# A change to a kernel

A Trainium2 kernel in Tile for eight cores. Each change is traced through the code before it is run; then its result is given, and at the end why.

## The inputs

From the reference program:

~~~python
kernel_name = 'mk_sandwich_d1_jaxref_r2_9a5a61'
~~~

The reference program's inputs, by name, type and shape, before any split over the cores:

~~~text
L0_attn_x: bfloat16 [2, 4096, 512]
L0_attn_w_qkv: bfloat16 [1536, 512]
L0_attn_w_proj: bfloat16 [512, 512]
L0_attn_b_proj: bfloat16 [512]
L0_ffn_Wq: bfloat16 [512, 512]
L0_ffn_Wk: bfloat16 [512, 512]
L0_ffn_Wv: bfloat16 [512, 512]
L0_ffn_Wqa: bfloat16 [512, 64]
L0_ffn_Wqb: bfloat16 [64, 512]
L0_ffn_Wka: bfloat16 [512, 64]
L0_ffn_Wkb: bfloat16 [64, 512]
L0_ffn_Wg1a: bfloat16 [512, 16]
L0_ffn_Wg1b: bfloat16 [16, 512]
L0_ffn_bg1: bfloat16 [512]
L0_ffn_Wg2a: bfloat16 [512, 16]
L0_ffn_Wg2b: bfloat16 [16, 512]
L0_ffn_bg2: bfloat16 [512]
L0_ffn_We: bfloat16 [512, 4]
L0_ffn_Wga: bfloat16 [512, 64]
L0_ffn_Wgb: bfloat16 [64, 512]
L0_ffn_norm_w: bfloat16 [64]
L0_ffn_Wo: bfloat16 [512, 512]
~~~

## The kernel

This version passes the check below.

~~~python
from concourse import mybir, bass
import concourse.tile as tile
from concourse.libnrt import get_dma_mask_from_physical, logical_to_physical_core_id
F = mybir.ActivationFunctionType
A = mybir.AluOpType
X = mybir.AxisListType
f32 = mybir.dt.float32
bf = mybir.dt.bfloat16
NCH = 8
P = 128
D = 512
GROUPS = [list(range(8))]
LN_EPS = 1e-5
ATT_EPS = 1.1920928955078125e-07
P_ATT = "L0_attn_"
P_FFN = "L0_ffn_"
def input_shard_spec():
    return {"L0_attn_x": ("core_a", ("core_b", "hbm"), None)}
def kernel(tc, ins, outs):
    nc = tc.nc
    v, s, g, pe, sy = nc.vector, nc.scalar, nc.gpsimd, nc.tensor, nc.sync
    out = outs[0]
    pid = nc.vector.partition_id()
    def order(prev, cur):
        if prev is not None:
            tc.add_manual_dep(
                cur.ins,
                prev.ins.name,
                mybir.DependencyInfo(mybir.DependencyClass.NoSync, mybir.DependencyReason.DATA),
                reason="psum group order",
            )
        return cur
    with tc.sbuf_pool(name="const", bufs=1) as cp, \
            tc.sbuf_pool(name="work", bufs=4) as wp, \
            tc.psum_pool(name="pmm", bufs=6) as pm, \
            tc.psum_pool(name="pacc", bufs=1) as pa:
        def mm(shape=(P, 512), dt=f32):
            return pm.tile(list(shape), dt, tag="mm", name="mm")
        def pipe(fn, n, lag=1, live=()):
            live, i, step = list(live), len(live), 0
            while live or i < n:
                if i < n and step % lag == 0:
                    live.append(fn(i))
                    i += 1
                step += 1
                keep = []
                for t in live:
                    try:
                        next(t)
                        keep.append(t)
                    except StopIteration:
                        pass
                live = keep
        def send_to(cc, sem, src_ap, dst_of, targets, acquire):
            for arm in tc.SwitchCoreId([mybir.EngineType.Pool], n=128):
                rank = arm.logical % 8
                def phys(r):
                    return logical_to_physical_core_id(arm.logical - rank + r) % 128
                for t in targets(rank):
                    cc.remote_dma(dst_of(rank), src_ap, remote_sem=sem, pid=phys(t) % 8, routing_id=arm.pa.rid,
                                  dma_engine_mask=get_dma_mask_from_physical(phys(rank), phys(t)))
                if not targets(rank):
                    cc.wait_entry_barrier(synchronizes=[])
                total = sum(bin(get_dma_mask_from_physical(phys(r), phys(rank))).count("1") for r in range(8) if rank in targets(r))
                if total:
                    cc.wait_inc(sem, total, acquire=acquire)
        early = tc.sbuf_pool(name="early", bufs=1)
        er = early.__enter__()
        xs = cp.tile([P, NCH, D], bf, name="xs")
        xv = ins["L0_attn_x"][0].rearrange("(c p) d -> p c d", p=P)
        wraw = er.tile([P, 16, D], bf, name="wraw")
        wqkv = ins["L0_attn_w_qkv"].rearrange("(o p) d -> p o d", p=P)
        def xload(i):
            sy.dma_start(out=xs[:, 2 * i:2 * i + 2, :], in_=xv[:, 2 * i:2 * i + 2, :])
        xload(0)
        sy.dma_start(out=wraw[:, 4:8, :], in_=wqkv[:, 4:8, :])
        sy.dma_start(out=wraw[:, 8:12, :], in_=wqkv[:, 8:12, :])
        for i in range(1, 4):
            xload(i)
        sy.dma_start(out=wraw[:, 0:4, :], in_=wqkv[:, 0:4, :])
        sy.dma_start(out=wraw[:, 12:16, :], in_=ins["L0_attn_w_proj"].rearrange("(o p) d -> p o d", p=P))
        def wload(name):
            t = cp.tile([P, 4, D], bf, name="w_" + name)
            sy.dma_start(out=t[:], in_=ins[P_FFN + name].rearrange("(k p) d -> p k d", p=P))
            return t
        wsm = cp.tile([P, 4, 260], bf, name="wsm")
        v.memset(wsm[:], 0.0)
        with nc.allow_non_contiguous_dma(reason="small weights"):
            for nm, c0, w in (("Wqa", 0, 64), ("Wka", 64, 64), ("Wga", 128, 64), ("Wg1a", 192, 16), ("Wg2a", 224, 16), ("We", 256, 4)):
                sy.dma_start(out=wsm[:, :, c0:c0 + w], in_=ins[P_FFN + nm].rearrange("(k p) d -> p k d", p=P))
        xT = cp.tile([P, 4, NCH * P], bf, name="xT")
        for c in range(2, NCH):
            sy.dma_start_transpose(out=xT[:, :, c * P:(c + 1) * P], in_=xs[:, c, :])
        wb = cp.tile([P, 5, D], bf, name="wb")
        v.memset(wb[:], 0.0)
        wbq, wbk, wbg, wbz1, wbz2 = [wb[:, i, :] for i in range(5)]
        sy.dma_start(out=wb[0:64, 0, :], in_=ins[P_FFN + "Wqb"][:])
        sy.dma_start(out=wb[64:128, 1, :], in_=ins[P_FFN + "Wkb"][:])
        sy.dma_start(out=wb[0:64, 2, :], in_=ins[P_FFN + "Wgb"][:])
        sy.dma_start(out=wb[64:80, 3, :], in_=ins[P_FFN + "Wg1b"][:])
        sy.dma_start(out=wb[80:81, 3, :], in_=ins[P_FFN + "bg1"][:].unsqueeze(0))
        sy.dma_start(out=wb[96:112, 4, :], in_=ins[P_FFN + "Wg2b"][:])
        sy.dma_start(out=wb[112:113, 4, :], in_=ins[P_FFN + "bg2"][:].unsqueeze(0))
        bpc = cp.tile([P, 4], bf, name="bpc")
        with nc.allow_non_contiguous_dma(reason="bias column"):
            sy.dma_start(out=bpc[:], in_=ins["L0_attn_b_proj"].rearrange("(k p) -> p k", p=P))
        bpr = cp.tile([1, D], bf, name="bpr")
        sy.dma_start(out=bpr[:], in_=ins["L0_attn_b_proj"][:].unsqueeze(0))
        nw = cp.tile([P, 1], bf, name="nw")
        sy.dma_start(out=nw[0:64, :], in_=ins[P_FFN + "norm_w"][:].unsqueeze(1))
        sy.dma_start(out=nw[64:128, :], in_=ins[P_FFN + "norm_w"][:].unsqueeze(1))
        wkv = cp.tile([P, 2, 4, D], bf, name="wkv")
        wq = wload("Wq")
        wo = wload("Wo")
        for i, nm in enumerate(("Wk", "Wv")):
            sy.dma_start(out=wkv[:, i], in_=ins[P_FFN + nm].rearrange("(k p) d -> p k d", p=P))
        ident = cp.tile([P, P], bf, name="ident")
        lmask = cp.tile([P, P], bf, name="lmask")
        tm = cp.tile([P, P], bf, name="tm")
        g.memset(ident[:], 1.0)
        g.affine_select(ident[:], ident[:], pattern=[[-1, P]], compare_op=A.is_equal, fill=0.0, base=0, channel_multiplier=1)
        g.memset(lmask[:], 1.0)
        g.affine_select(lmask[:], lmask[:], pattern=[[1, P]], compare_op=A.is_ge, fill=0.0, base=0, channel_multiplier=-1)
        g.memset(tm[:, 0:64], 1.0 / 16)
        g.affine_select(tm[:, 0:64], tm[:, 0:64], pattern=[[-1, 64]], compare_op=A.is_ge, fill=0.0, base=-1, channel_multiplier=1)
        g.memset(tm[64:128, 0:64], 0.0)
        g.memset(tm[:, 64:128], -1.0 / 16)
        g.affine_select(tm[:, 64:128], tm[:, 64:128], pattern=[[1, 64]], compare_op=A.is_ge, fill=0.0, base=64, channel_multiplier=-1)
        g.memset(tm[0:64, 64:128], 0.0)
        indh = cp.tile([P, 2], bf, name="indh")
        g.memset(indh[:], 0.0)
        g.memset(indh[0:64, 0:1], -1.0 / 16)
        g.memset(indh[64:128, 1:2], -1.0 / 16)
        bmask = cp.tile([P, 4], bf, name="bmask")
        g.memset(bmask[:], 0.0)
        for q in range(4):
            g.memset(bmask[32 * q:32 * q + 32, q:q + 1], 1.0)
        ones1 = cp.tile([1, P], bf, name="ones1")
        g.memset(ones1[:], 1.0)
        onesb = cp.tile([P, P], bf, name="onesb")
        v.memset(onesb[:], 1.0)
        selrow = cp.tile([P, P], bf, name="selrow")
        v.memset(selrow[:], 0.0)
        v.memset(selrow[0:1, 80:81], 1.0)
        v.memset(selrow[0:1, 112:113], 1.0)
        eps = cp.tile([P, 1], f32, name="eps")
        v.memset(eps[:], LN_EPS)
        hpow = cp.tile([P, 16], f32, name="hpow")
        v.memset(hpow[:, 0:8], -0.5)
        v.memset(hpow[:, 8:16], 0.5)
        def rsqrt(dst, var, n, scale=1.0, inv=None, pool=True):
            t = wp.tile([P, 8], f32, tag="rs_t", name="rs_t", bufs=8)
            if pool:
                v.tensor_scalar(t[:, 0:n], var, LN_EPS, None, op0=A.add)
                g.tensor_tensor(dst, t[:, 0:n], hpow[:, 0:n], op=A.pow)
                if inv is not None:
                    g.tensor_tensor(inv, t[:, 0:n], hpow[:, 8:8 + n], op=A.pow)
                return
            act(t[:, 0:n], var, F.Ln, bias=eps[:], scale=float(scale))
            act(dst, t[:, 0:n], F.Exp, scale=-0.5)
        def ln_stats(src, rs, pool=True):
            st = wp.tile([P, 6], f32, tag="ln_st", name="ln_st", bufs=8)
            mv = wp.tile([P, 2], f32, tag="ln_mv", name="ln_mv", bufs=8)
            v.bn_stats(st[:], src)
            v.bn_aggr(mv[:], st[:])
            rsqrt(rs, mv[:, 1:2], 1, pool=pool)
            return mv
        jk = er.tile([P, 4, D], bf, name="jk")
        wmean = er.tile([P, 12], f32, name="wmean")
        first = {}
        def centre(blk):
            for o in range(4):
                r = blk * 4 + o
                if blk == 0:
                    order(first["kk"], v.tensor_scalar(jk[:, o, :], wraw[:, r, :], 1.0 / D, 0.0, op0=A.mult, op1=A.add, accum_out=wmean[:, r:r + 1]))
                elif o < 3:
                    v.tensor_scalar(jk[:, o, :], wraw[:, r, :], 1.0 / D, 0.0, op0=A.mult, op1=A.add, accum_out=wmean[:, r:r + 1])
                else:
                    s.activation(jk[:, o, :], wraw[:, r, :], F.Copy, scale=1.0 / D, accum_out=wmean[:, r:r + 1])
            for o in range(4):
                r = blk * 4 + o
                v.tensor_scalar(wraw[:, r, :], wraw[:, r, :], wmean[:, r:r + 1], None, op0=A.subtract)
        wT = er.tile([P, 4, 2048], bf, name="wT")
        cnt = [0]
        def evac(o_, i_):
            cnt[0] += 1
            if cnt[0] % 2:
                s.copy(o_, i_)
            else:
                first["ev"] = v.tensor_copy(o_, i_)
        def wtrans(blk):
            for i in range(4):
                pt = mm((P, 512), bf)
                for o in range(4):
                    pe.transpose(pt[:, o * P:(o + 1) * P], wraw[:, blk * 4 + o, i * P:(i + 1) * P], ident[:])
                evac(wT[:, i, blk * 512:(blk + 1) * 512], pt[:])
        def transpose4(dst, src):
            pt = mm((P, 4, P), bf)
            for i in range(4):
                pe.transpose(pt[:, i, :], src[:, i * P:(i + 1) * P], ident[:])
            s.copy(dst, pt[:])
        cx0 = pa.tile([P, 2, 256], f32, tag="acc0", name="cx0")
        cx1 = pa.tile([P, 2, 256], f32, tag="acc1", name="cx1")
        cx = [cx0, cx1]
        vx_t = []
        for i in range(4):
            vx = er.tile([P, 4, 129], bf, name=f"vx{i}")
            g.memset(vx[:, :, 128:129], 1.0)
            vx_t.append(vx)
        sdA = cp.tile([P, NCH], f32, name="sdA")
        def x_stats(c):
            st = wp.tile([P, 6], f32, tag="ln_st", name="ln_st", bufs=8)
            mv = wp.tile([P, 2], f32, tag="ln_mv", name="ln_mv", bufs=8)
            rs = wp.tile([P, 1], f32, tag="ln_rs", name="ln_rs", bufs=8)
            order(first.get("ev"), v.bn_stats(st[:], xs[:, c, :]))
            v.bn_aggr(mv[:], st[:])
            rsqrt(rs[:], mv[:, 1:2], 1, inv=sdA[:, c:c + 1])
            return rs
        rs_first = []
        for c in range(2):
            transpose4(xT[:, :, c * P:(c + 1) * P], xs[:, c, :])
            rs_first.append(x_stats(c))
        for blk in (1, 2):
            centre(blk)
            wtrans(blk)
        prev = [None, None]
        lgA = cp.tile([P, NCH, 4], f32, name="lgA")
        def l1a(c):
            ts = slice(c * P, (c + 1) * P)
            if c > 1:
                rs = x_stats(c)
            else:
                rs = rs_first[c]
            if c == 3:
                centre(0)
                for o in range(4):
                    sy.dma_start_transpose(out=wT[:, :, o * P:(o + 1) * P], in_=wraw[:, o, :])
            yield
            yield
            kp = mm()
            for i in range(4):
                pe.matmul(kp[:], lhsT=xT[:, i, ts], rhs=wT[:, i, 512:1024], start=i == 0, stop=i == 3)
            kk = er.tile([P, D], bf, tag="kk", name="kk", bufs=4)
            kki = v.tensor_scalar(kk[:], kp[:], 0.0, rs[:], op0=A.max, op1=A.mult)
            first.setdefault("kk", kki)
            vp = mm()
            for i in range(4):
                pe.matmul(vp[:], lhsT=xT[:, i, ts], rhs=wT[:, i, 1024:1536], start=i == 0, stop=i == 3)
            vx = vx_t[c % 4]
            s.activation(vx[:, :, 0:128], vp[:].rearrange("p (a b) -> p a b", a=4), F.Copy, scale=rs[:])
            ep = mm((P, 4))
            for i in range(4):
                pe.matmul(ep[:], lhsT=xT[:, i, ts], rhs=wsm[:, i, 256:260], start=i == 0, stop=i == 3)
            v.tensor_copy(lgA[:, c, :], ep[:])
            yield
            for gi in range(4):
                m = pe.matmul(cx[gi // 2][:, gi % 2, 0:129], lhsT=kk[:, gi * P:(gi + 1) * P], rhs=vx[:, gi, :],
                              start=(c == 0 and gi % 2 == 0), stop=(c == NCH - 1), skip_group_check=True)
                prev[gi // 2] = order(prev[gi // 2], m)
            yield
        pipe(l1a, NCH, 1)
        w2p = mm((P, 7, 4))
        for cb in range(4):
            for ob_ in range(4):
                pe.matmul(w2p[:, cb, :], lhsT=wraw[:, 12 + ob_, cb * P:(cb + 1) * P], rhs=wsm[:, ob_, 256:260], start=ob_ == 0, stop=ob_ == 3)
        for i in range(4):
            pe.matmul(w2p[:, 4, :], lhsT=onesb[:], rhs=wsm[:, i, 256:260], start=i == 0, stop=i == 3)
        for i in range(4):
            pe.matmul(w2p[0:1, 5, :], lhsT=bpc[:, i:i + 1], rhs=wsm[:, i, 256:260], start=i == 0, stop=i == 3)
        w2f = cp.tile([P, 4, 4], f32, name="w2f")
        w2 = cp.tile([P, 4, 8], bf, name="w2")
        v.tensor_copy(w2f[:], w2p[:, 0:4, :])
        w2c = cp.tile([P, 4, 4], f32, name="w2c")
        swe = cp.tile([P, 4], f32, name="swe")
        v.tensor_copy(swe[:], w2p[:, 4, :])
        bwf = cp.tile([1, 4], f32, name="bwf")
        bw = cp.tile([1, 8], bf, name="bw")
        v.tensor_copy(bwf[:], w2p[0:1, 5, :])
        bwc = cp.tile([1, 4], f32, name="bwc")
        csend = cp.tile([P, 4, 33], bf, name="csend")
        for b in range(2):
            for q in range(4):
                v.tensor_copy(csend[32 * q:32 * q + 32, 2 * b:2 * b + 2, 0:32], cx[b][32 * q:32 * q + 32, :, 32 * q:32 * q + 32])
            v.tensor_copy(csend[:, 2 * b:2 * b + 2, 32:33], cx[b][:, :, 128:129])
        call = er.tile([P, 8, 132], bf, name="call")
        with tc.collective(replica_groups=GROUPS, shared_outs=[call[:]], sems=1) as cc:
            (recv,) = cc.sems
            inc = cc.remote_dma_broadcast_einops(call[:], csend[:].rearrange("p a b -> p (a b)"), remote_sem=recv, repeat="R p f -> S p R f")
            cc.wait_inc(recv, inc, acquire=[call[:]])
        nc.scalar.preload_act_table_set("softplus_and_others")
        qT = er.tile([P, 4, NCH * P], bf, name="qT")
        def qproj(h, gi):
            ts = slice(h * 512, (h + 1) * 512)
            qp = mm()
            for i in range(4):
                pe.matmul(qp[:], lhsT=wT[:, i, gi * P:(gi + 1) * P], rhs=xT[:, i, ts], start=i == 0, stop=i == 3)
            s.activation(qT[:, gi, ts], qp[:], F.Relu)
        wpm = er.tile([P, 4], f32, name="wpm")
        for i in range(4):
            pt = mm((P, 512), bf)
            for o in range(4):
                pe.transpose(pt[:, o * P:(o + 1) * P], wraw[:, 12 + o, i * P:(i + 1) * P], ident[:])
            s.activation(wT[:, i, 1536:2048], pt[:], F.Copy, accum_out=wpm[:, i:i + 1])
        s.activation(wpm[:], wpm[:], F.Copy, scale=-1.0 / D)
        for i in range(4):
            s.activation(wT[:, i, 1536:2048], wT[:, i, 1536:2048], F.Identity, bias=wpm[:, i:i + 1])
        bpm = er.tile([1, 1], f32, name="bpm")
        v.tensor_reduce(out=bpm[:], in_=bpr[:], op=A.add, axis=X.X)
        v.tensor_scalar(bpm[:], bpm[:], -1.0 / D, None, op0=A.mult)
        v.tensor_scalar(bpr[:], bpr[:], bpm[:], None, op0=A.add)
        for gi in range(4):
            qproj(0, gi)
        v.tensor_scalar(wq[:], wq[:], 0.125, None, op0=A.mult)
        v.tensor_scalar(wbq, wbq, 0.125, None, op0=A.mult)
        v.tensor_scalar(sdA[:], sdA[:], ATT_EPS, None, op0=A.mult)
        nwf = cp.tile([P, 1], f32, name="nwf")
        v.tensor_copy(nwf[:], nw[:])
        womean = er.tile([P, 4], f32, name="womean")
        for i in range(4):
            v.tensor_scalar(jk[:, i, :], wo[:, i, :], 1.0 / D, 0.0, op0=A.mult, op1=A.add, accum_out=womean[:, i:i + 1])
        for i in range(4):
            v.tensor_scalar(wo[:, i, :], wo[:, i, :], womean[:, i:i + 1], nwf[:], op0=A.subtract, op1=A.mult)
        with tc.high_priority():
            csum = cp.tile([P, 132], f32, name="csum")
            half = (pid // 4) * (4 * 132)
            v.tensor_reduce(out=csum[:], in_=call[:].rearrange("p r f -> p (r f)")[:, bass.ds(half, 528)].rearrange("p (r f) -> p f r", r=4), op=A.add, axis=X.X)
            bd = cp.tile([P, 4, 4, 33], bf, name="bd")
            for gi in range(4):
                v.tensor_tensor(bd[:, gi], csum[:].rearrange("p (a b) -> p a b", a=4)[:, gi:gi + 1, :].to_broadcast([P, 4, 33]),
                                bmask[:].unsqueeze(2).to_broadcast([P, 4, 33]), op=A.mult)
        g.tensor_tensor(w2c[:], wpm[:].unsqueeze(2).to_broadcast([P, 4, 4]), swe[:].unsqueeze(1).to_broadcast([P, 4, 4]), op=A.mult)
        g.tensor_tensor(w2f[:], w2f[:], w2c[:], op=A.add)
        g.tensor_copy(w2[:, :, 0:4], w2f[:])
        g.tensor_tensor(w2[:, :, 4:8], w2f[:], w2[:, :, 0:4], op=A.subtract)
        g.tensor_scalar(bwc[:], swe[0:1, :], bpm[:], None, op0=A.mult)
        g.tensor_tensor(bwf[:], bwf[:], bwc[:], op=A.add)
        g.tensor_copy(bw[:, 0:4], bwf[:])
        g.tensor_tensor(bw[:, 4:8], bwf[:], bw[:, 0:4], op=A.subtract)
        x1 = xs
        x3T = xT
        abs_ = cp.tile([P, 2, NCH * P], bf, name="abs")
        lgB = cp.tile([P, NCH, 8], f32, name="lgB")
        rs2 = cp.tile([P, NCH], f32, name="rs2")
        rs3 = cp.tile([P, NCH], f32, name="rs3")
        nbm = cp.tile([P, NCH], f32, name="nbm")
        sp1a = cp.tile([P, NCH, D], bf, name="sp1a")
        sp2a = cp.tile([P, NCH, D], bf, name="sp2a")
        sp1, sp2, tabl = [], [], []
        pre = None
        def act(*a_, **k_):
            return order(pre, s.activation(*a_, **k_))
        def l1b(c):
            ts = slice(c * P, (c + 1) * P)
            at = er.tile([P, D], bf, tag="at", name="at", bufs=4)
            for b in range(2):
                op = mm((P, 8, 33))
                for j in range(2):
                    gi = 2 * b + j
                    pe.matmul(op[:, 4 * j:4 * j + 4, :], lhsT=qT[:, gi, ts], rhs=bd[:, gi].rearrange("p a b -> p (a b)"), start=True, stop=True)
                z = wp.tile([P, 8], f32, tag="z", name="z")
                v.tensor_scalar(z[:], op[:, :, 32], sdA[:, c:c + 1], None, op0=A.add)
                v.reciprocal(z[:], z[:])
                v.tensor_tensor(at[:, b * 256:(b + 1) * 256].rearrange("p (a b) -> p a b", a=8), op[:, :, 0:32],
                                z[:].unsqueeze(2).to_broadcast([P, 8, 32]), op=A.mult)
            yield
            if c < 4:
                qproj(1, c)
            aT = er.tile([P, 4, P], bf, tag="aT", name="aT", bufs=8)
            transpose4(aT[:], at)
            yield
            yp = pa.tile([P, 512], f32, tag=f"acc{c % 2}", name="yp")
            pe.matmul(yp[:], lhsT=ones1[:], rhs=bpr[:], start=True, stop=False)
            for i in range(4):
                pe.matmul(yp[:], lhsT=aT[:, i, :], rhs=wT[:, i, 1536:2048], start=False, stop=i == 3)
            ssq = wp.tile([P, 1], f32, tag="ssq", name="ssq", bufs=8)
            sq2 = er.tile([P, D], bf, tag="yn", name="sq2", bufs=2)
            s.activation(sq2[:], yp[:], F.Square, accum_out=ssq[:])
            v.tensor_scalar(ssq[:], ssq[:], 1.0 / D, LN_EPS, op0=A.mult, op1=A.add)
            g.tensor_tensor(rs2[:, c:c + 1], ssq[:], hpow[:, 0:1], op=A.pow)
            yield
            v.scalar_tensor_tensor(x1[:, c, :], in0=yp[:], scalar=rs2[:, c:c + 1], in1=xs[:, c, :], op0=A.mult, op1=A.add)
            yield
            mv = ln_stats(x1[:, c, :], rs3[:, c:c + 1])
            v.tensor_scalar(nbm[:, c:c + 1], mv[:, 0:1], -1.0, None, op0=A.mult)
            xn = er.tile([P, D], bf, tag="kk", name="xn", bufs=4)
            v.tensor_scalar(xn[:], x1[:, c, :], mv[:, 0:1], rs3[:, c:c + 1], op0=A.subtract, op1=A.mult)
            yield
            transpose4(x3T[:, :, ts], xn)
            yield
            lp = mm((P, 264))
            pv = order(None, pe.matmul(lp[:, 256:264], lhsT=ones1[:], rhs=bw[:], start=True, stop=False, skip_group_check=True))
            for i in range(4):
                pv = order(pv, pe.matmul(lp[:, 256:264], lhsT=aT[:, i, :], rhs=w2[:, i, :], start=False, stop=i == 3, skip_group_check=True))
            for m_ in range(2):
                for i in range(4):
                    pv = order(pv, pe.matmul(lp[:, m_ * P:(m_ + 1) * P], lhsT=wsm[:, i, m_ * P:(m_ + 1) * P], rhs=x3T[:, i, ts], start=False, stop=(i == 3 and m_ == 0), skip_group_check=True))
            pv = order(pv, pe.matmul(lp[:, P:2 * P], lhsT=selrow[:], rhs=onesb[:], start=False, stop=True, skip_group_check=True))
            s.copy(abs_[:, :, ts], lp[:, 0:256].rearrange("p (a b) -> p a b", a=2))
            v.tensor_copy(lgB[:, c, :], lp[:, 256:264])
            yield
            for (lst, w_, nm) in ((sp1, wbz1, sp1a), (sp2, wbz2, sp2a)):
                zp = mm()
                pe.matmul(zp[:], lhsT=abs_[:, 1, ts], rhs=w_, start=True, stop=True)
                spt = nm[:, c, :]
                tabl.append(s.activation(spt, zp[:], F.Softplus, scale=-1.0))
                lst.append(spt)
            yield
        pipe(l1b, NCH, 1)
        abT = abs_[:, 0, :]
        smT = abs_[:, 1, :]
        early.__exit__(None, None, None)
        late = tc.sbuf_pool(name="late", bufs=1, reuse_waits="tile")
        dp = late.__enter__()
        ev0 = dp.tile([P, 8 * D], bf, name="ev0")
        g.memset(ev0[:, 0:3900], 0.0)
        g.memset(ev0[:, 0:3900].rearrange("p (a b) -> p a b", a=3)[:, :, 1280:1300], 1.0)
        f1 = tc.sbuf_pool(name="f1", bufs=1, reuse_waits="tile")
        fp = f1.__enter__()
        wk, wv = wkv[:, 0], wkv[:, 1]
        pre = nc.scalar.preload_act_table_set("natural_log_exp_and_others")
        for t in tabl:
            order(t, pre)
        lg = cp.tile([P, NCH, 4], f32, name="lg")
        v.tensor_tensor(lg[:], lgB[:, :, 0:4], lgB[:, :, 4:8], op=A.add)
        v.tensor_tensor(lg[:], lg[:], rs2[:].unsqueeze(2).to_broadcast([P, NCH, 4]), op=A.mult)
        v.tensor_tensor(lg[:], lg[:], lgA[:], op=A.add)
        lt_ = cp.tile([P, NCH, 4], f32, name="lt_")
        v.tensor_tensor(lt_[:], nbm[:].unsqueeze(2).to_broadcast([P, NCH, 4]), swe[:].unsqueeze(1).to_broadcast([P, NCH, 4]), op=A.mult)
        v.tensor_tensor(lg[:], lg[:], lt_[:], op=A.add)
        v.tensor_tensor(lg[:], lg[:], rs3[:].unsqueeze(2).to_broadcast([P, NCH, 4]), op=A.mult)
        lmx = cp.tile([P, NCH], f32, name="lmx")
        v.tensor_reduce(out=lmx[:], in_=lg[:], op=A.max, axis=X.X)
        oh = cp.tile([P, NCH, 4], f32, name="oh")
        v.tensor_tensor(oh[:], lg[:], lmx[:].unsqueeze(2).to_broadcast([P, NCH, 4]), op=A.is_equal)
        ld = cp.tile([P, NCH, 4], f32, name="ld")
        v.tensor_tensor(ld[:], lg[:], lmx[:].unsqueeze(2).to_broadcast([P, NCH, 4]), op=A.subtract)
        act(ld[:], ld[:], F.Exp)
        rw = cp.tile([P, NCH], f32, name="rw")
        v.tensor_reduce(out=rw[:], in_=ld[:], op=A.add, axis=X.X)
        v.reciprocal(rw[:], rw[:])
        ohb = cp.tile([P, NCH, 4], bf, name="ohb")
        v.tensor_copy(ohb[:], oh[:])
        rwoh = cp.tile([P, NCH, 4], bf, name="rwoh")
        v.tensor_tensor(rwoh[:], oh[:], rw[:].unsqueeze(2).to_broadcast([P, NCH, 4]), op=A.mult)
        ohh = cp.tile([P, NCH, 4, 2], bf, name="ohh")
        for h in range(2):
            v.tensor_scalar(ohh[:, :, :, h], oh[:], indh[:, h:h + 1], None, op0=A.mult)
        H = cp.tile([P, 20, 17], f32, name="H")
        v.memset(H[:, :, 16:17], 0.0)
        dd = cp.tile([P, 20, NCH], f32, name="dd")
        tme, m2 = [], []
        mkd = nc.dram_tensor("mkd", [1, NCH, 4, P], bf)
        S = dp.tile([P, NCH - 1, 1280], bf, name="S")
        send = cp.tile([P, 1300], bf, name="send")
        kg1T, kg2T, vs, last_exp = [], [], [], [None]
        def queries(ts):
            qp = mm((P, 4, P))
            pv = None
            for pr in range(4):
                for i in range(4):
                    pv = order(pv, pe.matmul(qp[:, pr, :], lhsT=wq[:, i, pr * P:(pr + 1) * P], rhs=x3T[:, i, ts], start=i == 0, stop=i == 3))
            return qp[:]
        kg2_i = {}
        EARLY = {(0, 2): [0], (1, 2): [1], (2, 2): [2], (6, 2): [3], (6, 3): [4], (7, 3): [5], (7, 4): [6]}
        def early_queries(c, seg):
            for e in EARLY.get((c, seg), []):
                es = slice(e * P, (e + 1) * P)
                s.copy(x3T[:, :, es], queries(es))
        def ph1(c):
            ts = slice(c * P, (c + 1) * P)
            kp = mm()
            for i in range(4):
                pe.matmul(kp[:], lhsT=x3T[:, i, ts], rhs=wk[:, i, :], start=i == 0, stop=i == 3)
            gm = mm()
            pe.matmul(gm[:], lhsT=tm[:], rhs=sp1[c], start=True, stop=True)
            eg = fp.tile([P, D], bf, tag="eg1", name="eg1", bufs=4)
            act(eg[:], gm[:], F.Exp, scale=-1.0)
            kg1 = fp.tile([P, D], bf, tag="kg1", name="kg1", bufs=8)
            v.tensor_tensor(kg1[:], kp[:], eg[:], op=A.mult)
            lp = mm((P, 8, 64))
            pe.matmul(lp[:], lhsT=abT[:, ts], rhs=wbk, start=True, stop=True)
            mx = wp.tile([P, 8], f32, tag="mx", name="mx")
            v.tensor_reduce(out=mx[:], in_=lp[:], op=A.max, axis=X.X)
            ls = fp.tile([P, 8, 64], f32, tag="ls", name="ls", bufs=4)
            s.copy(ls[:], lp[:])
            g.tensor_tensor(ls[:], ls[:], mx[:].unsqueeze(2).to_broadcast([P, 8, 64]), op=A.subtract)
            yield
            tp = mm((4, 2, P), bf)
            pe.transpose(tp[:, 0, :], ohb[:, c, :], ident[:])
            pe.transpose(tp[:, 1, :], rwoh[:, c, :], ident[:])
            oT = dp.tile([4, 2, P], bf, name=f"oT{c}")
            s.copy(oT[:], tp[:])
            sy.dma_start(out=mkd[0, c], in_=oT[:, 1, :])
            hp = mm((P, 20, 2))
            for pr in range(4):
                pe.matmul(hp[:, 4 * pr:4 * pr + 4, :], lhsT=sp2[c][:, pr * P:(pr + 1) * P], rhs=ohh[:, c].rearrange("p a b -> p (a b)"), start=True, stop=True)
                pe.matmul(hp[:, 16 + pr, :], lhsT=sp1[c][:, pr * P:(pr + 1) * P], rhs=indh[:], start=True, stop=True)
            v.tensor_copy(H[:, :, 2 * c:2 * c + 2], hp[:])
            Ep = mm((P, 2, P))
            pe.matmul(Ep[:], lhsT=oT[:, 0, :], rhs=oT[:].rearrange("p a b -> p (a b)"), start=True, stop=True)
            t = dp.tile([P, P], bf, tag="tme", name="tme", bufs=8)
            v.tensor_tensor(t[:], Ep[:, 0, :], tm[:], op=A.mult)
            tme.append(t)
            t = dp.tile([P, P], bf, tag="m2", name="m2", bufs=8)
            v.tensor_tensor(t[:], Ep[:, 1, :], lmask[:], op=A.mult)
            m2.append(t)
            vp = mm()
            for i in range(4):
                pe.matmul(vp[:], lhsT=x3T[:, i, ts], rhs=wv[:, i, :], start=i == 0, stop=i == 3)
            vt = dp.tile([P, D], bf, tag="vt", name="vt", bufs=8)
            s.copy(vt[:], vp[:])
            vs.append(vt)
            early_queries(c, 2)
            e1 = fp.tile([P, 8, 64], bf, tag="e1", name="e1", bufs=4)
            act(e1[:], ls[:], F.Exp)
            sm = wp.tile([P, 8], f32, tag="sm", name="sm", bufs=8)
            v.tensor_reduce(out=sm[:], in_=e1[:], op=A.add, axis=X.X)
            v.reciprocal(sm[:], sm[:])
            v.tensor_scalar(sm[:], sm[:], rw[:, c:c + 1], None, op0=A.mult)
            yield
            gm = mm()
            pe.matmul(gm[:], lhsT=tme[c][:], rhs=sp2[c], start=True, stop=True)
            eg = fp.tile([P, D], bf, tag="eg2", name="eg2", bufs=4)
            last_exp[0] = act(eg[:], gm[:], F.Exp, scale=-1.0)
            kg2u = fp.tile([P, 8, 64], bf, tag="kg2u", name="kg2u", bufs=4)
            v.tensor_tensor(kg2u[:], e1[:], eg[:].rearrange("p (a b) -> p a b", a=8), op=A.mult)
            kg2 = fp.tile([P, D], bf, tag="kg2", name="kg2", bufs=4)
            kg2_i[c] = g.tensor_tensor(kg2[:].rearrange("p (a b) -> p a b", a=8), kg2u[:], sm[:].unsqueeze(2).to_broadcast([P, 8, 64]), op=A.mult)
            t = dp.tile([P, 4, P], bf, tag="kg1T", name="kg1T", bufs=8)
            if c < 6:
                sy.dma_start_transpose(out=t[:], in_=kg1[:])
            else:
                transpose4(t[:], kg1)
            kg1T.append(t)
            early_queries(c, 3)
            vm = fp.tile([P, 8, 4, 64], bf, tag="vm", name="vm", bufs=3)
            v8 = vt[:].rearrange("p (a b) -> p a b", a=8)
            for e in range(2):
                v.tensor_scalar(vm[:, :, e, :], v8, oh[:, c, e:e + 1], None, op0=A.mult)
            act(vm[:, :, 2, :], v8, F.Copy, scale=oh[:, c, 2:3])
            g.tensor_tensor(vm[:, :, 3, :], v8, ohb[:, c, 3:4].unsqueeze(2).to_broadcast([P, 8, 64]), op=A.mult)
            yield
            t = dp.tile([P, 4, P], bf, tag="kg2T", name="kg2T", bufs=8)
            if c < 6:
                sy.dma_start_transpose(out=t[:], in_=kg2[:])
            else:
                transpose4(t[:], kg2)
            kg2T.append(t)
            w0 = pa.tile([P, 512], f32, tag="acc0", name="w0")
            w1 = pa.tile([P, 512], f32, tag="acc1", name="w1")
            wd = mm((P, 256))
            viaPE = c > 3
            if viaPE:
                pe.matmul(w0[:], lhsT=ident[:], rhs=S[:, c - 1, 0:512], start=True, stop=False, skip_group_check=True)
                pe.matmul(w1[:], lhsT=ident[:], rhs=S[:, c - 1, 512:1024], start=True, stop=False, skip_group_check=True)
                pe.matmul(wd[:], lhsT=ident[:], rhs=S[:, c - 1, 1024:1280], start=True, stop=False, skip_group_check=True)
            pw = None
            for h in range(8):
                pr, o = h // 2, 64 * (h % 2)
                w = (w0, w1)[pr // 2]
                pw = order(pw, pe.matmul(w[o:o + 64, (pr % 2) * 256:(pr % 2) * 256 + 256], lhsT=kg2[:, h * 64:h * 64 + 64],
                          rhs=vm[:, h].rearrange("p a b -> p (a b)"), start=(not viaPE and pr % 2 == 0), stop=True, skip_group_check=True))
                pw = order(pw, pe.matmul(wd[o:o + 64, pr * 64:pr * 64 + 64], lhsT=kg1[:, h * 64:h * 64 + 64],
                          rhs=vt[:, h * 64:h * 64 + 64], start=(not viaPE and pr == 0), stop=True, skip_group_check=True))
            dst = S[:, c, :] if c < NCH - 1 else send[:, 0:1280]
            v.tensor_tensor(dd[:, :, c], H[:, :, 2 * c + 1], H[:, :, 2 * c + 2], op=A.add)
            act(dd[:, :, c], dd[:, :, c], F.Exp)
            add = 0 < c <= 3
            if add:
                acc = fp.tile([P, 20, 64], f32, tag="sacc", name="sacc", bufs=2)
            for (w, a0, n) in ((w0, 0, 8), (w1, 8, 8), (wd, 16, 4)):
                if add:
                    v.tensor_tensor(acc[:, a0:a0 + n, :], w[:].rearrange("p (a b) -> p a b", b=64),
                                    S[:, c - 1, a0 * 64:(a0 + n) * 64].rearrange("p (a b) -> p a b", b=64), op=A.add)
                    continue
                v.tensor_tensor(dst[:, a0 * 64:(a0 + n) * 64].rearrange("p (a b) -> p a b", b=64),
                                w[:].rearrange("p (a b) -> p a b", b=64),
                                dd[:, a0:a0 + n, c:c + 1].to_broadcast([P, n, 64]), op=A.mult)
            early_queries(c, 4)
            if add:
                if c < 3:
                    yield
                order(kg2_i[c + 1] if c < 3 else None, (g if c < 3 else v).tensor_tensor(dst.rearrange("p (a b) -> p a b", b=64), acc[:], dd[:, :, c:c + 1].to_broadcast([P, 20, 64]), op=A.mult))
            yield
        pipe(ph1, NCH, 1)
        mkb = wkv[:].rearrange("p a b (c d) -> p (a b c) d", c=4).rearrange("p (c e) d -> p c e d", e=4)
        sy.dma_start(out=mkb, in_=mkd[:].to_broadcast([P, NCH, 4, P]))
        cum = cp.tile([P, 16, 20], f32, name="cum")
        v.tensor_reduce(out=cum[:, 15, :], in_=H[:], op=A.add, axis=X.X)
        act(send[:, 1280:1300], cum[:, 15, :], F.Exp)
        f1.__exit__(None, None, None)
        f2 = tc.sbuf_pool(name="f2", bufs=1, reuse_waits="tile")
        fp = f2.__enter__()
        evb = fp.tile([P, 2 * 8 * D], bf, name="evb")
        with tc.collective(replica_groups=GROUPS, shared_outs=[ev0[:]], sems=1) as cc:
            send_to(cc, cc.sems[0], send[:], lambda r: ev0[:, (r % 4) * 1300:(r % 4) * 1300 + 1300] if r % 4 < 3 else None,
                    lambda r: [r - r % 4 + t for t in (2, 3, 1) if t > r % 4], [ev0[:]])
        v.tensor_copy(cum[:, 0, :], H[:, :, 0])
        for i in range(1, 15):
            v.tensor_tensor(cum[:, i, :], cum[:, i - 1, :], H[:, :, i], op=A.add)
        pex = cp.tile([P, 15, 20], f32, name="pex")
        pexi = act(pex[:], cum[:, 0:15, :], F.Exp)
        Sin = dp.tile([P, 20, 64], bf, name="Sin")
        wgt = cp.tile([P, 20], f32, name="wgt")
        def incoming(after):
            with tc.high_priority():
                incoming_(after)
        def incoming_(after):
            def slot(i):
                return ev0[:, i * 1300:i * 1300 + 1280].rearrange("p (a b) -> p a b", b=64)
            def decay(i):
                return ev0[:, i * 1300 + 1280:i * 1300 + 1300]
            u = fp.tile([P, 20, 64], bf, tag="St", name="uS", bufs=3)
            order(after, v.tensor_tensor(wgt[:], decay(1), decay(2), op=A.mult))
            g.tensor_tensor(u[:], slot(1), decay(2).unsqueeze(2).to_broadcast([P, 20, 64]), op=A.mult)
            v.tensor_tensor(Sin[:], slot(0), wgt[:].unsqueeze(2).to_broadcast([P, 20, 64]), op=A.mult)
            v.tensor_tensor(Sin[:], Sin[:], slot(2), op=A.add)
            v.tensor_tensor(Sin[:], Sin[:], u[:], op=A.add)
        of = out.rearrange("b t d -> (b t) d").rearrange("(r c p) d -> c p r d", r=8, c=NCH, p=P)
        evd = nc.dram_tensor("evd", [8, P, D], bf)
        evd4 = nc.dram_tensor("evd4", [8, P, D], bf)
        evs = [evd[:], ev0[:]] + [evb[:, i * 8 * D:(i + 1) * 8 * D] for i in range(2)] + [evd4[:]]
        evs += [t[:].rearrange("p a b -> p (a b)") for t in (xT, sp1a, sp2a)]
        oc = []
        def open_round(j):
            outs_ = evs[0:5] if j == 0 else evs[5:]
            oc.append(tc.collective(replica_groups=GROUPS, shared_outs=outs_, sems=len(outs_), stream=f"out{j}"))
            oc.append(oc[-1].__enter__())
        def emit_piece(j):
            if j == 5:
                open_round(j)
            cc = oc[-1]
            sem = cc.sems[j if j < 5 else j - 5]
            if j in (0, 4):
                dst_of, whole = (lambda r: evs[j][r]), evs[j]
                landed, dst = evs[j][1:8], of[j].rearrange("p r d -> r p d")[1:8]
            else:
                dst_of, whole = (lambda r: evs[j][:, r * D:(r + 1) * D]), evs[j]
                landed, dst = evs[j].rearrange("p (r f) -> p r f", r=8)[:, 1:8, :], of[j][:, 1:8, :]
            send_to(cc, sem, xs[:, j, :], dst_of, lambda r: [0] if r else [], [whole])
            if j in (4, 7):
                oc[-2].__exit__(None, None, None)
            for arm in tc.SwitchCoreId([mybir.EngineType.SP], n=128):
                if arm.logical % 8 == 0:
                    sy.dma_start(out=of[j][:, 0, :], in_=xs[:, j, :])
                    sy.dma_start(out=dst, in_=landed)
        def ph2(c):
            ts = slice(c * P, (c + 1) * P)
            def entering():
                st = fp.tile([P, 20, 64], bf, tag="St", name="St", bufs=3)
                (g if c else v).tensor_tensor(st[:], Sin[:], pex[:, 2 * c, :].unsqueeze(2).to_broadcast([P, 20, 64]), op=A.mult)
                return st
            if c > 1:
                St = entering()
            qg = []
            for k, (spt, tmm) in enumerate(((sp1[c], tm), (sp2[c], tme[c]))):
                gT = mm((P, 4, P))
                for pr in range(4):
                    pe.matmul(gT[:, pr, :], lhsT=spt[:, pr * P:(pr + 1) * P], rhs=tmm[:], start=True, stop=True)
                eT = fp.tile([P, 4, P], bf, tag=f"eT{k}", name="eT", bufs=2)
                last_exp[0] = act(eT[:], gT[:], F.Exp)
                if k == 0:
                    qp = x3T[:, :, ts] if c < 7 else queries(ts)
                else:
                    qp = mm((P, 4, P))[:]
                    for pr in range(4):
                        pe.matmul(qp[:, pr, :], lhsT=wbq[:, pr * P:(pr + 1) * P], rhs=abT[:, ts], start=True, stop=True)
                t = fp.tile([P, 4, P], bf, tag=f"qg{k}", name="qg", bufs=3)
                v.tensor_tensor(t[:], qp, eT[:], op=A.mult)
                qg.append(t)
            yield
            qm = fp.tile([P, 4, 4, P], bf, tag="qm", name="qm", bufs=2)
            g.tensor_tensor(qm[:, 3], qg[1][:], mkb[:, c, 3:4, :].to_broadcast([P, 4, P]), op=A.mult)
            v.tensor_tensor(qm[:, 0:3], qg[1][:].unsqueeze(1).to_broadcast([P, 3, 4, P]), mkb[:, c, 0:3, :].unsqueeze(2).to_broadcast([P, 3, 4, P]), op=A.mult)
            am = [[None, None], [None, None]]
            for k, (kT, q_, msk) in enumerate(((kg1T[c], qg[0], lmask), (kg2T[c], qg[1], m2[c]))):
                aps = [mm((P, 4, P)), mm((P, 4, P))]
                for pr in range(4):
                    for par in range(2):
                        o = 64 * par
                        pe.matmul(aps[par][:, pr, :], lhsT=kT[o:o + 64, pr, :], rhs=q_[o:o + 64, pr, :], start=True, stop=True, tile_position=(o, 0))
                t = fp.tile([P, 2, 4, P], bf, tag=f"am{k}", name="am", bufs=2)
                src_ = fp.tile([P, 2, 4, P], bf, tag="amx", name="amx", bufs=2)
                for par in range(2):
                    s.copy(src_[:, par], aps[par][:])
                    am[k][par] = t[:, par]
                am_last = v.tensor_tensor(t[:].rearrange("p a b d -> p (a b) d"), src_[:].rearrange("p a b d -> p (a b) d"), msk[:].unsqueeze(1).to_broadcast([P, 8, P]), op=A.mult)
            if c == 0:
                incoming(am_last)
            if c <= 1:
                St = entering()
            yield
            Sl = S[:, c - 1, :].rearrange("p (a b) -> p a b", b=64) if c else None
            ss = wp.tile([P, 8], f32, tag="ss", name="ss")
            ops_ = [pa.tile([P, 4, 64], f32, tag=f"acc{par}", name="op") for par in range(2)]
            pv = None
            for pr in range(4):
                for e in range(5):
                    for par in range(2):
                        o = 64 * par
                        lt = qg[0][o:o + 64, pr, :] if e == 4 else qm[o:o + 64, e, pr, :]
                        rt = St[o:o + 64, 16 + pr, :] if e == 4 else St[o:o + 64, pr * 4 + e, :]
                        if c:
                            rl = Sl[o:o + 64, 16 + pr, :] if e == 4 else Sl[o:o + 64, pr * 4 + e, :]
                            pv = order(pv, pe.matmul(ops_[par][:, pr, :], lhsT=lt, rhs=rl, start=(pr == 0 and e == 0), stop=False, tile_position=(o, 0), skip_group_check=True))
                        pv = order(pv, pe.matmul(ops_[par][:, pr, :], lhsT=lt, rhs=rt, start=(not c and pr == 0 and e == 0), stop=False, tile_position=(o, 0), skip_group_check=True))
            for pr in range(4):
                for par in range(2):
                    h = 2 * pr + par
                    for k in range(2):
                        pv = order(pv, pe.matmul(ops_[par][:, pr, :], lhsT=am[k][par][:, pr, :], rhs=vs[c][:, h * 64:h * 64 + 64], start=False, stop=(pr == 3 and k == 1), skip_group_check=True))
            os_ = fp.tile([P, 4, 2, 64], bf, tag="os", name="os", bufs=2)
            for par in range(2):
                s.copy(os_[:, :, par, :], ops_[par][:])
            yield
            if c == 0:
                open_round(0)
            o8 = os_[:].rearrange("p a b d -> p (a b) d")
            sq = fp.tile([P, 8, 64], bf, tag="sq", name="sq", bufs=1)
            v.tensor_tensor(sq[:], o8, o8, op=A.mult)
            v.tensor_reduce(out=ss[:], in_=sq[:], op=A.add, axis=X.X)
            rr = wp.tile([P, 8], f32, tag="rr", name="rr")
            rsqrt(rr[:], ss[:], 8, scale=1.0 / 64, pool=False)
            ob = fp.tile([P, 8, 64], bf, tag="ob", name="ob", bufs=3)
            v.tensor_tensor(ob[:], o8, sg[c][:].rearrange("p (a d) -> p a d", a=8), op=A.mult)
            yield
            (g if c < NCH - 2 else v).tensor_tensor(ob[:], ob[:], rr[:].unsqueeze(2).to_broadcast([P, 8, 64]), op=A.mult)
            oTt = fp.tile([P, 4, P], bf, tag="aT", name="oTt", bufs=2)
            transpose4(oTt[:], ob[:].rearrange("p a d -> p (a d)"))
            yield
            yp = mm()
            for i in range(4):
                pe.matmul(yp[:], lhsT=oTt[:, i, :], rhs=wo[:, i, :], start=i == 0, stop=i == 3)
            rsF = wp.tile([P, 1], f32, tag="rsF", name="rsF")
            ssq = wp.tile([P, 1], f32, tag="ssq", name="ssq", bufs=8)
            sq2 = fp.tile([P, D], bf, tag="yn", name="sq2", bufs=1)
            act(sq2[:], yp[:], F.Square, accum_out=ssq[:])
            rsqrt(rsF[:], ssq[:], 1, scale=1.0 / D, pool=False)
            yield
            v.scalar_tensor_tensor(xs[:, c, :], in0=yp[:], scalar=rsF[:], in1=x1[:, c, :], op0=A.mult, op1=A.add)
            if c < 4:
                yield
            emit_piece(c)
            yield
        with tc.manual_schedule(engines={mybir.EngineType.Pool}):
            c0, c1 = ph2(0), ph2(1)
            next(c0)
            next(c1)
            next(c0)
            sg, tabl2 = [], []
            for c in range(NCH):
                ts = slice(c * P, (c + 1) * P)
                gp = mm()
                pe.matmul(gp[:], lhsT=smT[:, ts], rhs=wbg, start=True, stop=True)
                t = dp.tile([P, D], bf, tag="sg", name="sg", bufs=8)
                tabl2.append(order(pexi, order(last_exp[0], s.activation(t[:], gp[:], F.Silu))))
                sg.append(t)
            pre2 = nc.scalar.preload_act_table_set("natural_log_exp_and_others")
            for t in tabl2:
                order(t, pre2)
            pre = pre2
            pipe(ph2, NCH, 1, live=[c0, c1])
        f2.__exit__(None, None, None)
        late.__exit__(None, None, None)
~~~

## The check

Each version is built for the chip and then run in the instruction-level simulator with its race detector on. The run must end, and the outputs must be finite and agree with the reference within bounds. A version can fail by a data race, a semaphore race, a deadlock, NaN or inf, wrong values, a read of memory that it has not written, or a refusal by the build. The simulator fills memory that was never written with NaN and refuses most reads of bytes that still belong to an earlier tile. Tile gives a tile its slot at its first write; tiles of one tag take their slots in the order in which the code first writes them, while other ready work may be reordered; a deadlock over slots is found when the kernel is built. The race detector takes semaphore waits and drains, with what follows from them, as order. Queue order serves between TensorE's matmuls and transposes, except in the row-tile case below; on another engine it does not order a compute instruction's write after an earlier compute instruction's read, whatever the distance. It also counts as data races, when nothing orders them, two engines on one PSUM bank and 32-partition quadrant, reads included; two matmuls from different row tiles of one tiling mode into one bank and quadrant; and two Pool instructions in which different Q7 cores both read or both write the same 16 partitions, the cores being counted from each operand's start partition. A wait on an engine's compute instruction covers its earlier compute instructions. Most reads of SBUF or PSUM bytes last written under another tensor's name are refused, padding included.

## Change 1, to the kernel above

~~~diff
--- before.py
+++ after.py
@@ -363,7 +363,7 @@
                 v.tensor_tensor(at[:, b * 256:(b + 1) * 256].rearrange("p (a b) -> p a b", a=8), op[:, :, 0:32],
                                 z[:].unsqueeze(2).to_broadcast([P, 8, 32]), op=A.mult)
             yield
-            if c < 4:
+            if c < 0:
                 qproj(1, c)
             aT = er.tile([P, 4, P], bf, tag="aT", name="aT", bufs=8)
             transpose4(aT[:], at)
@@ -738,7 +738,7 @@
             rsqrt(rsF[:], ssq[:], 1, scale=1.0 / D, pool=False)
             yield
             v.scalar_tensor_tensor(xs[:, c, :], in0=yp[:], scalar=rsF[:], in1=x1[:, c, :], op0=A.mult, op1=A.add)
-            if c < 4:
+            if c < 0:
                 yield
             emit_piece(c)
             yield
~~~

### Trace

1. The hunks.
 - Hunk 1, in `l1b`: the guard on `qproj(1, c)` goes from `c < 4` to `c < 0`. It touches `qT` (tag `qT`, SBUF pool `early`), a `mm` PSUM slot per call, `wT` and `xT`.
 - Hunk 2, near the end of `ph2`: the guard on a bare `yield` before `emit_piece(c)` goes from `c < 4` to `c < 0`. It touches the trace position of the pieces 0 to 3 on Pool and SP, with their semaphores in `oc`.

2. Hunk 1, the trips. `pipe(l1b, NCH, 1)` calls `l1b(c)` for c = 0 to 7. Before, c = 0, 1, 2, 3 passed the guard and ran `qproj(1, 0)` to `qproj(1, 3)`. After, 0 < 0, 3 < 0 and 7 < 0 are all false, so there are zero calls from this place.

3. Who else writes `qT`? Its only writer is `s.activation(qT[:, gi, ts], qp[:], F.Relu)` inside `qproj`, with `ts = slice(h * 512, (h + 1) * 512)`. The other caller is `for gi in range(4): qproj(0, gi)`, thus h = 0 and columns 0 to 511 for each gi. The tile is `[P, 4, 1024]` in bf16, 8192 bytes per partition. Written are 4 x 512 x 2 = 4096 bytes. The columns 512 to 1023 of each gi, the other 4096 bytes, have no writer. No `memset` of `qT` is in the text.

4. Who reads those columns? `pe.matmul(op[:, 4 * j:4 * j + 4, :], lhsT=qT[:, gi, ts], ...)` with `ts = slice(c * P, (c + 1) * P)`. Trip c = 0 reads 0 to 127, written. Trip c = 3 reads 384 to 511, written. Trip c = 4, b = 0, j = 0 reads `qT[:, 0, 512:640]`, never written. Trip c = 7 reads 896 to 1023, never written. All four gi are read in each such trip.

5. Could the bytes hold something valid from before? `qT` has its own tag and one buffer in `early`, which is open from the start; `late` comes only after `early.__exit__`. No printed tile is released into that place before `qT` takes its slot. So the bytes are untouched and the simulator's fill there is NaN. If another tile had held them, the read would be refused on that ground too. Either way the read is of bytes that this tile did not write.

6. Where would it go if the read were let through? `op` becomes NaN for c = 4 to 7, then `z`, `at`, `aT`, `yp`, `x1` and the output rows. The Trainium skill's TensorE page states that a matmul is `lhsT.T @ rhs`, so a NaN stationary operand reaches every output row that it feeds. The mask `bd` does not help, since NaN times zero is NaN. The fault is thus certain on every core and every schedule.

7. Hunk 2, the trips. For c = 0 to 3 the step after `v.scalar_tensor_tensor(xs[:, c, :], ...)` now runs `emit_piece(c)` at once. Does a Pool instruction in manual order then wait on one that stands behind it? The piece sends `xs[:, c, :]`, which needs `yp`, `rsF` and `x1`; the last Pool input is the `ob` multiplication by `rr`, traced two yields earlier. So it stands ahead in the Pool queue.

8. Does the order of pieces change? Before, piece 3 ran one step late, in the same pass as piece 4, with 3 ahead because `live` is kept in order. After, the pieces 0 to 7 fall one per step. `open_round(0)` stands in c = 0 before its piece, and `open_round(5)` in piece 5 after piece 4's `__exit__` call at j = 4: `oc[-2].__exit__` acts on round 0. The indices `j` and `j - 5` are unchanged, and so are the totals of `wait_inc`.

9. Could the earlier `wait_inc` on rank 0 close a cycle? Ranks 1 to 7 send piece j without waiting on rank 0's later work; rank 0 waits for seven senders, each of which reaches its own piece j. Nothing here leads back to rank 0.

10. Weighing. Hunk 2 closes on the queue order of step 7. Hunk 1 leaves half of `qT` without a writer, and `l1b(4)` reads it first, long before any `ph2` work. The forecast is a read of never written memory at that matmul; NaN in the results is the same fault seen later.

Verdict before the run: it reads memory that it has not written, or goes out of bounds (chance of passing: 2 in 100).

### Result

The version read memory that it had not written, or went out of bounds.

~~~text
concourse.bass_interp.WorkerFailure: Worker process crashed during simulation: 1 (exit code 1), 2 (exit code 1), 3 (exit code 1), 4 (exit code 1), 5 (exit code 1), 6 (exit code 1), 7 (exit code 1), 8 (exit code 1)
Worker 1 raised RuntimeError: Attempt to read data for sbuf tensor qT_607 (id: 85) accessed memory that's uninitialized
(The other workers' errors are in this exception's `raised`, and on stderr.)
~~~

## Trying a fix

Steps 3 and 4 found this fault: `qT_607` in the message is `qT`, whose columns 512 to 1023 lost their writer with `c < 0` before `qproj(1, c)`. The four calls must precede `l1b(4)`; beside `qproj(0, gi)`, they leave `l1b` free of them.

~~~diff
--- before.py
+++ after.py
@@ -311,4 +311,6 @@
         for gi in range(4):
             qproj(0, gi)
+        for gi in range(4):
+            qproj(1, gi)
         v.tensor_scalar(wq[:], wq[:], 0.125, None, op0=A.mult)
         v.tensor_scalar(wbq, wbq, 0.125, None, op0=A.mult)
@@ -364,6 +366,4 @@
                                 z[:].unsqueeze(2).to_broadcast([P, 8, 32]), op=A.mult)
             yield
-            if c < 0:
-                qproj(1, c)
             aT = er.tile([P, 4, P], bf, tag="aT", name="aT", bufs=8)
             transpose4(aT[:], at)
~~~

All 1024 columns of each `qT` group are now written before `l1b` starts, from complete `wT` and `xT`, and before `x3T` overwrites `xT`. No tile is added; the same four `mm` slots are only taken earlier. The remaining risk is hunk 2, which the first fault hid: pieces 0 to 3 stand one step earlier in the Pool order, but their Pool inputs still stand ahead of them. That leaves little against a pass. Chance of passing: 91 in 100.

The patched version passed the check.

The run confirms that four `qproj(1, gi)` calls ahead of `l1b` give every read of `qT` its writer; the patched version was not run on a chip. The patch cures the fault. It gives up the tracing of these calls between the trips of `l1b`, while `l1b` stays without them as in the change. Hunk 2 passed together with the moved calls.

## Why change 1 failed

The rule is the check's: a version can fail by a read of memory that it has not written, here a matmul's read of its operand. Before the change, `if c < 4:` let trips 0 to 3 of `l1b` fill the second half of the columns, one `gi` each, and the fourth call is traced ahead of trip 4, because `live` keeps the trips in order.

A chip would be harmed too (not run): by the code, attention for chunks 4 to 7 would use whatever bytes lie there instead of the projected queries.

The trace in hindsight. The forecast was right; steps 3 and 4 decided it, and they hold. Step 5 assumes that the slot held no earlier tile; the message's "uninitialized" agrees. The trace named no second fault. Its doubts about the dropped `yield`, in steps 7 to 9, are settled under the simulator for the patched version, which keeps `if c < 0:` before `emit_piece(c)` and passes.

To carry over. When a change disables a guarded call inside a pipelined loop, list every writer of the buffer that the call fills and compare the columns still written with those that the later trips read.
